# Attention scores and gate terms moved from the first sweep's epilogue to VectorE dot products in the second sweep, and degree counting moved from mask matmuls to a VectorE running count

A Trainium2 kernel in Tile, reviewed for correctness before it was run.

## The reference

~~~python
import numpy as np
import jax
import jax.numpy as jnp
def _softmax(x, axis=-1):
    return jax.nn.softmax(x, axis=axis)
def _gelu(x):
    return jax.nn.gelu(x, approximate=True)
def _silu(x):
    return jax.nn.silu(x)
def _sigmoid(x):
    return jax.nn.sigmoid(x)
def _layernorm(x, axis=-1, eps=1e-5):
    m = jnp.mean(x, axis=axis, keepdims=True)
    v = jnp.var(x, axis=axis, keepdims=True)
    return (x - m) / jnp.sqrt(v + eps)
def _scatter_add(tgt, idx, src, axis=0):
    return tgt.at[idx].add(src)
def _segment_sum(src, seg, n):
    return jax.ops.segment_sum(src, seg, n)
kernel_name = 'mk_adj_resnorm_d4_adj_512_a36b6e'
def setup_inputs(seed: int = 0):
    np.random.seed(seed)
    _w = jnp.asarray
    def _rec_inputs():
        import jax
        import jax.numpy as jnp
        _gk = jax.random.key(seed)
        x = -0.0002928 + 1 * jax.random.normal(jax.random.fold_in(_gk, 1), (2708, 512), jnp.float32)
        _w = (1.0 + jnp.arange(2708, dtype=jnp.float32)) ** -0.5
        _w = _w / _w.mean()
        _pij = jnp.clip(0.00590842 * _w[:, None] * _w[None, :], 0.0, 1.0)
        _a = jax.random.uniform(jax.random.fold_in(_gk, 2), (2708, 2708)) < _pij
        _a = jnp.logical_or(_a, jnp.swapaxes(_a, -1, -2))
        _a = jnp.logical_or(_a, jnp.eye(2708, dtype=bool))
        _af = _a.astype(jnp.float32)
        _af = _af * jax.random.uniform(jax.random.fold_in(_gk, 3), (2708, 2708), jnp.float32, 0.05, 5.41998)
        adj = _af
        return x, adj
    x, adj = _rec_inputs()
    def _L0_gnn_setup():
        import jax, jax.numpy as jnp
        import numpy as np
        N = 8192
        D = 512
        EPS = 1e-12
        key = jax.random.key(seed)
        k1, k2 = jax.random.split(key)
        cur = jax.random.normal(k1, (N, D), dtype=jnp.float32)
        incidence_m = jax.random.normal(k2, (N, N), dtype=jnp.float32)
        return {'cur': cur, 'incidence_m': incidence_m}
    _L0_gnn_all = _L0_gnn_setup()
    _L0_gnn_in = {k: v for k, v in _L0_gnn_all.items() if k in ()}
    del _L0_gnn_all
    def _L1_gnn_setup():
        import jax, jax.numpy as jnp
        import numpy as np
        N = 6144
        D_IN = 512
        D_OUT = 512
        DENSITY = 0.005
        key = jax.random.key(seed)
        ks = jax.random.split(key, 12)
        x = jax.random.normal(ks[0], (N, D_IN), dtype=jnp.float32)
        adj_a = (jax.random.uniform(ks[1], (N, N)) < DENSITY).astype(jnp.float32)
        adj_b = (jax.random.uniform(ks[2], (N, N)) < DENSITY).astype(jnp.float32)
        W_sa = jax.random.normal(ks[3], (D_IN, D_OUT), dtype=jnp.float32) * (1.414 / np.sqrt(D_IN + D_OUT))
        a_sa = jax.random.normal(ks[4], (1, 2 * D_OUT), dtype=jnp.float32) * (1.414 / np.sqrt(1 + 2 * D_OUT))
        stdv = 1.0 / np.sqrt(D_OUT)
        W_gcnb = jax.random.uniform(ks[5], (D_IN, D_OUT), minval=-stdv, maxval=stdv, dtype=jnp.float32)
        b_gcnb = jax.random.uniform(ks[6], (D_OUT,), minval=-stdv, maxval=stdv, dtype=jnp.float32)
        s = 1.0 / np.sqrt(2 * D_IN)
        Wa = jax.random.uniform(ks[7], (1, 2 * D_IN), minval=-s, maxval=s, dtype=jnp.float32)
        ba = jax.random.uniform(ks[8], (1,), minval=-s, maxval=s, dtype=jnp.float32)
        Wb = jax.random.uniform(ks[9], (1, 2 * D_IN), minval=-s, maxval=s, dtype=jnp.float32)
        bb = jax.random.uniform(ks[10], (1,), minval=-s, maxval=s, dtype=jnp.float32)
        return {'x': x, 'adj_a': adj_a, 'adj_b': adj_b, 'W_sa': W_sa, 'a_sa': a_sa, 'W_gcnb': W_gcnb, 'b_gcnb': b_gcnb, 'Wa': Wa, 'ba': ba, 'Wb': Wb, 'bb': bb}
    _L1_gnn_all = _L1_gnn_setup()
    _L1_gnn_in = {k: v for k, v in _L1_gnn_all.items() if k in ('W_sa', 'a_sa', 'W_gcnb', 'b_gcnb', 'Wa', 'ba', 'Wb', 'bb', )}
    del _L1_gnn_all
    def _L2_gnn_setup():
        import jax, jax.numpy as jnp
        import numpy as np
        N = 8192
        IN_F = 512
        OUT_F = 512
        N_NEI = 4
        key = jax.random.key(seed)
        kx, ka, kw = jax.random.split(key, 3)
        x = jax.random.normal(kx, (N, IN_F), dtype=jnp.float32)
        adj_norm = jax.random.normal(ka, (N, N), dtype=jnp.float32) / jnp.sqrt(N).astype(jnp.float32)
        kaiming_std = np.sqrt(2.0 / IN_F).astype(np.float32)
        weight = jax.random.normal(kw, (N_NEI, IN_F, OUT_F), dtype=jnp.float32) * kaiming_std
        return {'x': x, 'adj_norm': adj_norm, 'weight': weight}
    _L2_gnn_all = _L2_gnn_setup()
    _L2_gnn_in = {k: v for k, v in _L2_gnn_all.items() if k in ('weight', )}
    del _L2_gnn_all
    def _L3_gnn_setup():
        import jax, jax.numpy as jnp
        import numpy as np
        N = 16384
        D_IN = 512
        D_OUT = 512
        AVG_DEG = 32.0
        key = jax.random.key(seed)
        k1, k2, k3, k4 = jax.random.split(key, 4)
        p = AVG_DEG / N
        adjacency = (jax.random.uniform(k1, (N, N)) < p).astype(jnp.float32)
        adjacency = jnp.maximum(adjacency, adjacency.T)
        node_degree = jnp.sum(adjacency, axis=1, keepdims=True) + 1.0
        x = jax.random.normal(k2, (N, D_IN), dtype=jnp.float32)
        W = jax.random.normal(k3, (D_IN, D_OUT), dtype=jnp.float32) * (1.0 / np.sqrt(D_IN))
        b = jax.random.normal(k4, (D_OUT,), dtype=jnp.float32) * 0.01
        return {'x': x, 'adjacency': adjacency, 'node_degree': node_degree, 'W': W, 'b': b}
    _L3_gnn_all = _L3_gnn_setup()
    _L3_gnn_in = {k: v for k, v in _L3_gnn_all.items() if k in ('W', 'b', )}
    del _L3_gnn_all
    return {
        "x": x,
        "adj": adj,
        "L1_gnn_W_sa": _L1_gnn_in["W_sa"],
        "L1_gnn_a_sa": _L1_gnn_in["a_sa"],
        "L1_gnn_W_gcnb": _L1_gnn_in["W_gcnb"],
        "L1_gnn_b_gcnb": _L1_gnn_in["b_gcnb"],
        "L1_gnn_Wa": _L1_gnn_in["Wa"],
        "L1_gnn_ba": _L1_gnn_in["ba"],
        "L1_gnn_Wb": _L1_gnn_in["Wb"],
        "L1_gnn_bb": _L1_gnn_in["bb"],
        "L2_gnn_weight": _L2_gnn_in["weight"],
        "L3_gnn_W": _L3_gnn_in["W"],
        "L3_gnn_b": _L3_gnn_in["b"],
    }
def reference(x, adj, L1_gnn_W_sa, L1_gnn_a_sa, L1_gnn_W_gcnb, L1_gnn_b_gcnb, L1_gnn_Wa, L1_gnn_ba, L1_gnn_Wb, L1_gnn_bb, L2_gnn_weight, L3_gnn_W, L3_gnn_b):
    import jax
    import jax.numpy as jnp
    def _L0_gnn_ref(cur, incidence_m):
        import jax, jax.numpy as jnp
        import numpy as np
        N = 8192
        D = 512
        EPS = 1e-12
        mask = incidence_m > 0
        head = jax.lax.stop_gradient(mask.astype(incidence_m.dtype))
        head = head / jnp.maximum(jnp.sqrt(jnp.sum(head * head, axis=-1, keepdims=True)), EPS)
        inc = incidence_m + head
        edge_fea = inc @ cur
        edge_degree = jnp.sum(inc, axis=-1, keepdims=True)
        return edge_fea / edge_degree
    def _L1_gnn_ref(x, adj_a, adj_b, W_sa, a_sa, W_gcnb, b_gcnb, Wa, ba, Wb, bb):
        import jax, jax.numpy as jnp
        import numpy as np
        N = 6144
        D_IN = 512
        D_OUT = 512
        DENSITY = 0.005
        type_sum_a = adj_a @ x
        type_sum_b = adj_b @ x
        attn_a = jax.nn.sigmoid(jnp.concatenate([type_sum_a, x], axis=1) @ Wa.T + ba)
        attn_b = jax.nn.sigmoid(jnp.concatenate([type_sum_b, x], axis=1) @ Wb.T + bb)
        h = x @ W_sa
        Hd = h.shape[1]
        s_left = h @ a_sa[0, :Hd]
        s_right = h @ a_sa[0, Hd:]
        scores = s_left[:, None] + s_right[None, :]
        e = jnp.where(adj_a != 0, jnp.exp(-jax.nn.leaky_relu(scores, 0.01)), 0.0)
        attn = e / (jnp.sum(e, axis=1, keepdims=True) + 1e-05)
        x_a = attn @ h
        x_b = adj_b @ (x @ W_gcnb) + b_gcnb
        return jax.nn.sigmoid(attn_a * x_a + attn_b * x_b)
    def _L2_gnn_ref(x, adj_norm, weight):
        import jax, jax.numpy as jnp
        import numpy as np
        N = 8192
        IN_F = 512
        OUT_F = 512
        N_NEI = 4
        out = x @ weight[0]
        p = x
        for idx in range(1, N_NEI):
            p = adj_norm @ p
            out = out + p @ weight[idx]
        return out
    def _L3_gnn_ref(x, adjacency, node_degree, W, b):
        import jax, jax.numpy as jnp
        import numpy as np
        N = 16384
        D_IN = 512
        D_OUT = 512
        AVG_DEG = 32.0
        n = adjacency.shape[0]
        a_hat = adjacency + jnp.eye(n, dtype=adjacency.dtype)
        dinv = jax.lax.rsqrt(node_degree)
        a_norm = dinv * a_hat * dinv
        pooled = a_norm @ x + x
        return jax.nn.relu(pooled @ W + b)
    deg = jnp.maximum((adj != 0).astype(jnp.float32).sum(-1), 1.0)
    x = _layernorm(x + _L0_gnn_ref(x, adj), axis=-1)
    x = _layernorm(x + _L1_gnn_ref(x, adj, adj, L1_gnn_W_sa, L1_gnn_a_sa, L1_gnn_W_gcnb, L1_gnn_b_gcnb, L1_gnn_Wa, L1_gnn_ba, L1_gnn_Wb, L1_gnn_bb), axis=-1)
    x = _layernorm(x + _L2_gnn_ref(x, adj, L2_gnn_weight), axis=-1)
    x = _layernorm(x + _L3_gnn_ref(x, adj, deg[..., None], L3_gnn_W, L3_gnn_b), axis=-1)
    return x
~~~

## The kernel before

This version passed the check below.

~~~python
from contextlib import ExitStack
import concourse.bass as bass
import concourse.tile as tile
from concourse import mybir
from concourse._compat import with_exitstack
from concourse.masks import make_identity
F32 = mybir.dt.float32
BF = mybir.dt.bfloat16
AF = mybir.ActivationFunctionType
ALU = mybir.AluOpType
P = 128
EPS = 1e-5
NH = 1354
KT = 11
RANGES = [(0, 384), (384, 384), (768, 256), (1024, 330)]
RANGES0 = [(768, 256), (0, 384), (384, 384), (1024, 330)]
PLAIN = dict(P1=0, P7=1, P5=2, P6=3, P4=4, P3=5, P2=6)
FIRST = [("11", "B11", "a"), ("12", "B21", "a"), ("11", "B12", "b"), ("12", "B22", "b"),
         ("21", "B11", "c"), ("22", "B21", "c"), ("21", "B12", "d"), ("22", "B22", "d")]
STAT = dict(P1="B11", P7="T3", P5="T1", P6="T2", P2="B21", P4="T4", P3="B22")
MOV = dict(P1="11", P7="s3", P5="21", P6="11", P2="12", P4="22", P3="11")
RING = 42
START = 5.0
NTMP = 9
def wt(k):
    return min(P, NH - k * P) if k < KT else P
@with_exitstack
def gnn_kernel(ctx: ExitStack, tc: tile.TileContext, x, adjT, w_sa, a_sa, w_gcn, b_gcn, wab, bab, w_hop, w_out,
               b_out, out):
    nc = tc.nc
    N, D = x.shape
    NT = 2 * KT
    DC = D // P
    HD = D // 2
    assert N == 2 * NH and D == 512
    const = ctx.enter_context(tc.tile_pool(name="const", bufs=1))
    feat = ctx.enter_context(tc.tile_pool(name="feat", bufs=1))
    pool = ctx.enter_context(tc.tile_pool(name="pool", bufs=1))
    small = ctx.enter_context(tc.tile_pool(name="small", bufs=6))
    psum = ctx.enter_context(tc.tile_pool(name="psum", bufs=1, space=bass.MemoryType.PSUM))
    dram = ctx.enter_context(tc.tile_pool(name="dram", bufs=1, space=bass.MemoryType.DRAM))
    ident = const.tile([P, P], F32, name="ident")
    make_identity(nc, ident)
    ones_bf = const.tile([P, P], BF, name="ones_bf")
    nc.vector.memset(ones_bf, 1.0)
    ones_f = const.tile([P, 1], F32, name="ones_f")
    nc.vector.memset(ones_f, 1.0)
    neg_half = const.tile([P, 1], F32, name="neg_half")
    nc.vector.memset(neg_half, -0.5)
    neg_s = const.tile([P, NT], F32, name="neg_s")
    neg_s01 = const.tile([P, NT], F32, name="neg_s01")
    g_col = const.tile([P, NT], F32, name="g_col")
    nc.vector.memset(g_col, 0.0)
    gate_x = const.tile([P, NT, 2], F32, name="gate_x")
    gate = const.tile([P, NT, 2], F32, name="gate")
    rcol = const.tile([P, NT, 2], F32, name="rcol")
    rdeg = const.tile([P, NT], F32, name="rdeg")
    wab_sb = const.tile([P, 2 * DC, 2], F32, name="wab_sb")
    bab_sb = const.tile([P, 2], F32, name="bab_sb")
    vmat = const.tile([P, DC, 4], F32, name="vmat")
    def feature(nm):
        return [dram.tile([wt(t % KT), D], F32, name=f"{nm}{t}", tag=f"{nm}{t}") for t in range(NT)]
    X1, XB, X2, Y0, Y1, Y2, X3 = (feature(nm) for nm in ("X1_", "XB_", "X2_", "Y0_", "Y1_", "Y2_", "X3_"))
    X0 = [x[h * NH + k * P : h * NH + k * P + wt(k), :] for h in range(2) for k in range(KT)]
    OUT = [out[h * NH + k * P : h * NH + k * P + wt(k), :] for h in range(2) for k in range(KT)]
    X2T, X3T, SROW, DROW = ({(R0, h): dram.tile([c, w], F32, name=f"{nm}{R0}_{h}", tag=f"{nm}{R0}_{h}")
                             for R0, w in RANGES for h in range(2)}
                            for nm, c in (("X2T", D), ("X3T", D), ("SR", 2), ("DR", 1)))
    def bcast(src, n):
        return bass.AP(tensor=src.tensor, offset=src.offset, ap=[[0, P], [1, n]])
    def ring_tile(nm):
        return pool.tile([P, 384], F32, name=nm, tag="ring", bufs=RING)
    def tmp(nm):
        return pool.tile([P, 384], F32, name=nm, tag="tmp", bufs=NTMP)
    def trans(nm):
        return pool.tile([P, 384], F32, name=nm, tag="ring", bufs=RING)
    def nat(nm):
        return pool.tile([P, D], F32, name=nm, tag="nat", bufs=6)
    def mask_tile():
        return pool.tile([P, 384], BF, name="mask", tag="mask", bufs=6)
    def bank(nm, shape=None):
        return psum.tile(shape or [P, D], F32, name=nm, tag="x", bufs=8)
    events = []
    def at(pos, fn):
        events.append((pos, len(events), fn))
    X = {}
    def feat_tile(s, k):
        if k < KT:
            return feat.tile([P, HD], F32, name=f"{s}_{k}", tag=f"{s}_{k}")
        return feat.tile([P, HD], F32, name=f"{s}_{k}", tag=f"e{k}_0")
    EXT = {"T3": (1, 0), "T1": (1, 1), "T2": (2, 0), "B21": (2, 1), "T4": (3, 0), "B22": (3, 1)}
    ext = {}
    def ext_tile(s, k):
        if s == "B11":
            return feat.tile([P, HD], F32, name=f"eB{k}", tag=f"eB{k}")
        i, half = EXT[s]
        if (k, i) not in ext:
            ext[k, i] = feat.tile([P, D], F32, name=f"e{k}_{i}", tag=f"e{k}_{i}")
        return ext[k, i][:, half * HD : (half + 1) * HD]
    def load_w(src, k):
        ts = []
        for c in range(DC):
            t = feat.tile([P, D], F32, name=f"w{k}_{c}", tag=f"e{k}_{c}")
            nc.scalar.dma_start(out=t, in_=src[c * P : (c + 1) * P, :])
            ts.append(t)
        return ts
    def new_x(s, k):
        X[s, k] = feat_tile(s, k) if k < KT else ext_tile(s, k)
        return X[s, k]
    b12 = {}
    def x_sums(k):
        w = wt(k)
        b = b12.pop(k)
        b11, b22 = X["B11", k], X["B22", k]
        for d, i, j in (("T1", b, b11), ("T2", b22, "T1"), ("T3", b22, b)):
            j = X[j, k] if isinstance(j, str) else j
            o = b if d == "T3" and ("B12", k) in X else new_x(d, k)
            nc.vector.tensor_tensor(o[:w], i[:w], j[:w], ALU.subtract)
        X.pop(("B12", k), None)
    def x_last(k):
        w = wt(k)
        nc.vector.tensor_tensor(new_x("T4", k)[:w], X["B21", k][:w], X["T2", k][:w], ALU.subtract)
    def b12_tile(k):
        b12[k] = pool.tile([P, HD], F32, name="b12", tag="b12", bufs=4)
        return b12[k]
    def x_source(src, k):
        if k < KT:
            lo, hi = src[k], src[KT + k]
        else:
            e = (k - KT) * P
            lo, hi = src[0][e : e + P, :], src[0][HD + e : HD + e + P, :]
        return lo[:, :HD], lo[:, HD:], hi[:, :HD], hi[:, HD:]
    def x_load(src, k, s, eng):
        w = wt(k)
        q = x_source(src, k)[("B11", "B12", "B21", "B22").index(s)]
        t = b12_tile(k) if s == "B12" else new_x(s, k)
        eng.dma_start(out=t[:w], in_=q)
    def next_x(base, src, sums=0.95, halves=-0.25):
        q = nc.gpsimd
        for k in range(KT):
            f = k / KT
            if (k * P) < RANGES[-1][0]:
                at(base - 5.8 + f, lambda k=k: x_load(src, k, "B11", q))
                at(base - 1.85 + f, lambda k=k: x_load(src, k, "B22", q))
                at(base - 1.84 + f, lambda k=k: x_load(src, k, "B12", q))
                at(base - 1.55 + f, lambda k=k: x_sums(k))
                at(base - 0.85 + f, lambda k=k: x_load(src, k, "B21", q))
                at(base + 0.1 + f, lambda k=k: x_last(k))
            else:
                at(base + halves + 0.05 * (k - 8), lambda k=k: x_load(src, k, "B22", q))
                at(base + max(halves, 0.1) + 0.05 * (k - 8), lambda k=k: x_load(src, k, "B21", q))
                at(base + sums + 0.03 * (k - 8), lambda k=k: x_sums(k))
                at(base + sums + 0.4 + 0.03 * (k - 8), lambda k=k: x_last(k))
    def next_ext(base, src):
        for k in (KT, KT + 1):
            def go(k=k):
                ext.clear() if k == KT else None
                for s in ("B11",):
                    x_load([src], k, s, nc.scalar)
            at(base + 0.2, go)
            def rest(k=k):
                for s in ("B22", "B12", "B21"):
                    x_load([src], k, s, nc.scalar)
                x_sums(k)
                x_last(k)
            at(base + 1.05 + 0.2 * (k - KT), rest)
    def sweep(base, nk, ranges, prep=None, extra=None, done=None, evac=None, ext_src=None, lead=0.0, first=False,
              late=None, sums=False):
        A, spare = {}, {}
        for r, (R0, n) in enumerate(ranges):
            plain = first and r == 0
            pb = base + 7 * r - plain
            ph = PLAIN
            ks = range(nk)
            def load(ij, k, R0=R0, n=n, r=r, plain=plain):
                hi, hj = int(ij[0]) - 1, int(ij[1]) - 1
                w = wt(k)
                if plain and ij == "22" and k >= KT - 8:
                    i = k - (KT - 8)
                    if i % 2 == 0:
                        spare[i // 2] = feat.tile([P, D], F32, name="aw", tag=f"e{KT + 1}_{i // 2}")
                    t = spare[i // 2][:, i % 2 * HD : i % 2 * HD + n]
                else:
                    t = ring_tile("a" + ij)
                if k < KT:
                    j0 = hj * NH + k * P
                    src = adjT[j0 : j0 + w, hi * NH + R0 : hi * NH + R0 + n]
                else:
                    e = hj * HD + (k - KT) * P
                    src = ext_src[R0, hi][e : e + P, :]
                nc.sync.dma_start(out=t[:w, :n], in_=src)
                A[r, ij, k] = t
            def prepare(ij, k, r=r, R0=R0, n=n):
                prep(r, R0, n, int(ij[0]) - 1, int(ij[1]) - 1, k, A[r, ij, k])
            def comb(dst, a, b, op, k, n=n, r=r, R0=R0):
                w = wt(k)
                if dst == "s3":
                    A[r, "s3", k] = ring_tile("s3")
                nc.vector.tensor_tensor(A[r, dst, k][:w, :n], A[r, a, k][:w, :n], A[r, b, k][:w, :n], op)
                if sums and (dst, a) in (("21", "21"), ("11", "12")):
                    add_run(R0, int(dst == "21"), n, w, A[r, dst, k])
            when = {"11": (-1.0, 1.0), "21": (-0.4, 1.0), "22": (0.75, 0.8), "12": (3.2, 1.0)}
            cw = {"s3": 0.3, "s1": 1.25, "s2": 2.1, "s4": 4.3}
            pw = {ij: (p + 0.3, f) for ij, (p, f) in when.items()}
            if plain:
                when = {"11": (-4.0, 0.2), "12": (-3.8, 0.2), "21": (-2.4, 0.4), "22": (-1.6, 0.4)}
                pw = {"11": (-0.9, 0.6), "12": (-0.3, 0.6), "21": (3.3, 0.9), "22": (4.1, 0.9)}
            for ij in ("11", "21", "22", "12"):
                for k in ks:
                    p, f = when[ij]
                    at(pb + p - lead + f * k / nk, lambda ij=ij, k=k, load=load: load(ij, k))
                    if prep is not None and k < KT:
                        p, f = pw[ij]
                        at(pb + p + f * k / nk, lambda ij=ij, k=k, prepare=prepare: prepare(ij, k))
            for k in ks if not plain else ():
                f = 0.75 * k / nk
                at(pb + cw["s3"] + f, lambda k=k, comb=comb: comb("s3", "11", "21", ALU.subtract, k))
                at(pb + cw["s1"] + f, lambda k=k, comb=comb: comb("21", "21", "22", ALU.add, k))
                at(pb + cw["s2"] + f, lambda k=k, comb=comb: comb("11", "21", "11", ALU.subtract, k))
                at(pb + cw["s4"] + f, lambda k=k, comb=comb: comb("11", "12", "11", ALU.subtract, k))
            B = {}
            def step(p, k, k0, k1, B=B, n=n, r=r):
                home, start = {"P1": ("u", 1), "P6": ("u", 0), "P7": ("c", 1), "P4": ("c", 0), "P5": ("d", 1),
                               "P3": ("d", 0), "P2": ("a", 1)}[p]
                w = wt(k)
                for c in range(2):
                    if k == k0 and start:
                        B[home, c] = bank("acc" + home)
                    nc.tensor.matmul(B[home, c][:, :n], X[STAT[p], k][:w, c * P : (c + 1) * P],
                                     A[r, MOV[p], k][:w, :n], start=bool(start and k == k0), stop=k == k1,
                                     skip_group_check=True)
            def plain_step(i, k, B=B, n=n, r=r):
                ij, st, home = FIRST[i]
                w = wt(k)
                for c in range(2):
                    if k == 0 and i % 2 == 0:
                        B[home, c] = bank("acc" + home)
                    nc.tensor.matmul(B[home, c][:, :n], X[st, k][:w, c * P : (c + 1) * P], A[r, ij, k][:w, :n],
                                     start=i % 2 == 0 and k == 0, stop=i % 2 == 1 and k == nk - 1)
            if plain:
                for i in range(8):
                    for k in ks:
                        at(pb + i + k / nk, lambda i=i, k=k, step=plain_step: step(i, k))
            for p, i in ph.items() if not plain else ():
                order = list(ks)
                pos = {k: i + k / nk for k in ks}
                if p == "P1" and r == 0 and late is not None:
                    order = [k for k in ks if not 8 <= k < KT] + [8, 9, 10]
                    pos.update({k: i + j / nk for j, k in enumerate(order)})
                    pos.update({k: i + late + 0.05 * (k - 8) for k in (8, 9, 10)})
                for k in ks:
                    at(pb + pos[k], lambda p=p, k=k, step=step, o=order: step(p, k, o[0], o[-1]))
            T = {}
            C = {}
            def copy_out(nm, home, T=T, B=B, n=n):
                for c in range(2):
                    T[nm, c] = tmp(nm)
                    nc.scalar.copy(T[nm, c][:, :n], B[home, c][:, :n])
            def add(nm, t, other, h, e, T=T, B=B, C=C, n=n):
                for c in range(2):
                    o = B[other, c] if len(other) == 1 else T[other, c]
                    d = T[t, c] if nm == t else tmp(nm)
                    nc.vector.tensor_tensor(d[:, :n], T[t, c][:, :n], o[:, :n], ALU.add)
                    T[nm, c] = d
                    if h is not None:
                        C[h, 2 * e + c] = d
            e = 1.02
            if plain:
                def whole(home, h, e, C=C, B=B, n=n):
                    for c in range(2):
                        C[h, 2 * e + c] = tmp("C")
                        nc.scalar.copy(C[h, 2 * e + c][:, :n], B[home, c][:, :n])
                for i, (home, h, e) in enumerate((("a", 0, 0), ("b", 0, 1), ("c", 1, 0), ("d", 1, 1))):
                    at(pb + 2 * i + 2.02, lambda a=(home, h, e), f=whole: f(*a))
            else:
                at(pb + ph["P1"] + e + (late or 0 if r == 0 else 0), lambda f=copy_out: f("P1c", "u"))
                at(pb + ph["P7"] + e, lambda f=copy_out: f("W", "c"))
                at(pb + ph["P5"] + e, lambda f=add: f("W", "W", "d", None, None))
                at(pb + ph["P6"] + e, lambda f=copy_out: f("U2", "u"))
                at(pb + ph["P6"] + e + 0.02, lambda f=add: f("W", "W", "U2", 1, 1))
                at(pb + ph["P2"] + e, lambda f=add: f("P1c", "P1c", "a", 0, 0))
                at(pb + ph["P4"] + e, lambda f=add: f("C21", "U2", "c", 1, 0))
                at(pb + ph["P3"] + e, lambda f=add: f("U2", "U2", "d", 0, 1))
            if extra is not None:
                extra(pb, r, R0, n, A)
            for h in (1, 0):
                ts = list(range(R0 // P, (R0 + n + P - 1) // P))
                last = r == len(ranges) - 1
                p0 = pb + (5.15 if h else 7.12) if not plain else pb + (8.12 if h else 4.15)
                done(p0, 0.12 if last and not h else 0.3, last, R0, n, h, C,
                     [(h * KT + k, k * P - R0, wt(k)) for k in ts])
    def layernorm(dsts, y, w, on_scalar=False):
        st = small.tile([P, 6], F32, name="st")
        nc.vector.bn_stats(st[:w], y[:w])
        mv = small.tile([P, 2], F32, name="mv")
        nc.vector.bn_aggr(mv[:w], st[:w])
        rstd = small.tile([P, 2], F32, name="rstd")
        nc.vector.tensor_scalar(rstd[:w, 0:1], mv[:w, 1:2], EPS, None, ALU.add)
        nc.gpsimd.tensor_tensor(rstd[:w, 1:2], rstd[:w, 0:1], neg_half[:w], ALU.pow)
        if on_scalar:
            nc.vector.scalar_tensor_tensor(rstd[:w, 0:1], mv[:w, 0:1], -1.0, rstd[:w, 1:2], ALU.mult, ALU.mult)
        for d, c0, c1 in dsts:
            if on_scalar:
                nc.scalar.activation(d[:w], y[:w, c0:c1], AF.Identity, bias=rstd[:w, 0:1], scale=rstd[:w, 1:2])
                continue
            nc.vector.tensor_scalar(d[:w], y[:w, c0:c1], mv[:w, 0:1], rstd[:w, 1:2], ALU.subtract, ALU.mult)
    def targets(t, direct, nm):
        if direct:
            k = t % KT
            return [(new_x("B11", k), 0, HD), (b12_tile(k), HD, D)]
        o = nat(nm)
        return [(o, 0, D)]
    def store(dst, dsts, w):
        for d, c0, c1 in dsts:
            nc.gpsimd.dma_start(out=dst[:, c0:c1], in_=d[:w])
    def cols(dsts, c):
        for d, c0, c1 in dsts:
            if c0 <= c * P < c1:
                return d[:, c * P - c0 : (c + 1) * P - c0]
    def untranspose(C, h, lo, w):
        ps = bank("ps_n")
        for c in range(DC):
            nc.tensor.transpose(ps[:w, c * P : (c + 1) * P], C[h, c][:, lo : lo + w], ident)
        return ps
    def transposed(dsts, w):
        ps = bank("ps_t", [P, DC, P])
        for c in range(DC):
            nc.tensor.transpose(ps[:, c, :w], cols(dsts, c)[:w], ident[:w, :w])
        t = pool.tile([P, DC, P], F32, name="xT", tag="xT", bufs=2)
        nc.scalar.copy(t[:, :, :w], ps[:, :, :w])
        return t
    def dense(lhs, wts, w):
        ps = bank("ps_d")
        for c in range(DC):
            nc.tensor.matmul(ps[:w], lhs(c), wts[c], start=c == 0, stop=c == DC - 1)
        return ps
    def fetch(src, nm="ld"):
        t = nat(nm)
        nc.sync.dma_start(out=t[: src.shape[0]], in_=src)
        return t
    def store_T(dst, xT, lo, w):
        nc.gpsimd.dma_start(out=dst[:, lo : lo + w].rearrange("(c p) i -> p c i", p=P), in_=xT[:, :, :w])
    S = [28.0 * s for s in range(8)]
    row, run, rd = {}, {}, {}
    cnt = {}
    def tiles_of(R0, n):
        return list(range(R0 // P, (R0 + n + P - 1) // P))
    def count_load(R0, n, h, i):
        w = wt(i % KT)
        t = pool.tile([P, 384], F32, name="cl", tag="cl", bufs=4)
        j0 = (i // KT) * NH + (i % KT) * P
        nc.gpsimd.dma_start(out=t[:w, :n], in_=adjT[j0 : j0 + w, h * NH + R0 : h * NH + R0 + n])
        cnt[R0, h, i] = t
    def count_mask(R0, n, h, i, t=None, on_vector=False):
        w = wt(i % KT)
        t = cnt.pop((R0, h, i)) if t is None else t
        cnt[R0, h, i] = m = mask_tile()
        if on_vector:
            nc.vector.tensor_scalar(m[:w, :n], t[:w, :n], 0.0, None, ALU.is_gt)
        else:
            nc.scalar.activation(m[:w, :n], t[:w, :n], AF.Sign)
            nc.scalar.activation(m[:w, :n], m[:w, :n], AF.Relu)
    def count_tile(R0, n, h, i):
        w = wt(i % KT)
        m = cnt.pop((R0, h, i))
        if i == 0:
            cnt[h] = bank("cnt", [P, 4])
        for j, q in enumerate(tiles_of(R0, n)):
            wq = wt(q)
            nc.tensor.matmul(cnt[h][:wq, j : j + 1], m[:w, q * P - R0 : q * P - R0 + wq], ones_bf[:w, 0:1],
                             start=i == 0 and j == 0, stop=i == NT - 1, skip_group_check=True)
    def count_row(R0, n, h):
        ts = tiles_of(R0, n)
        r = small.tile([P, 2, 4], F32, name="r", bufs=2)
        ps = cnt.pop(h)
        if wt(ts[-1]) < P:
            nc.vector.memset(r[:, 0, :], 1.0)
        for j, q in enumerate(ts):
            nc.vector.tensor_scalar(r[: wt(q), 0, j : j + 1], ps[: wt(q), j : j + 1], 1.0, None, ALU.max)
        m = len(ts)
        nc.gpsimd.tensor_tensor(r[:, 1, :m], r[:, 0, :m], neg_half.to_broadcast([P, m]), ALU.pow)
        cnt[R0, h] = r
    def spread_row(R0, n, h):
        r = cnt.pop((R0, h))
        pr = bank("pr")
        for j, q in enumerate(tiles_of(R0, n)):
            w = wt(q)
            nc.tensor.transpose(pr[:, q * P - R0 : q * P - R0 + w], r[:w, 1, j : j + 1].to_broadcast([w, P]),
                                ident[:w, :w])
        row[R0, h] = ring_tile("row")
        nc.scalar.copy(row[R0, h][:, :n], pr[:, :n])
    def add_run(R0, h, n, w, t):
        if (R0, h) not in run:
            run[R0, h] = ring_tile("run")
            nc.vector.tensor_copy(run[R0, h][:, :n], t[:, :n])
        else:
            nc.vector.tensor_tensor(run[R0, h][:w, :n], run[R0, h][:w, :n], t[:w, :n], ALU.add)
    def prep0(r, R0, n, h, hj, k, a):
        w = wt(k)
        t = trans("s")
        nc.vector.scalar_tensor_tensor(t[:w, :n], a[:w, :n], 0.0, row[R0, h][:w, :n], ALU.is_gt, ALU.mult)
        nc.vector.tensor_tensor(a[:w, :n], a[:w, :n], t[:w, :n], ALU.add)
    def run_sums(R0, n, h, after, quarters=True):
        ps = bank("rs", [P, 4])
        t = run[R0, h] if h and quarters else run.pop((R0, h))
        if quarters and h == 0:
            o = run.pop((R0, 1))
            nc.vector.tensor_tensor(t[:, :n], t[:, :n], o[:, :n], ALU.add)
        ts = list(range(R0 // P, (R0 + n + P - 1) // P))
        for i, k in enumerate(ts):
            nc.tensor.matmul(ps[: wt(k), i : i + 1], t[:, k * P - R0 : k * P - R0 + wt(k)], ones_f, start=True,
                             stop=True)
        r = small.tile([P, 4], F32, name="rd", bufs=4)
        for i, k in enumerate(ts):
            after(r[: wt(k), i : i + 1], ps[: wt(k), i : i + 1], h * KT + k, wt(k))
            rd[h * KT + k] = r[:, i : i + 1]
    def extra0(pb, r, R0, n, A):
        if r == 0:
            for h, p, d in ((0, -3.7, 0.05), (1, 1.9, 0.055)):
                for i in range(NT):
                    a = lambda h=h, i=i: A[0, f"{h + 1}{i // KT + 1}", i % KT]
                    at(pb + p + d * (i - 2 * h), lambda h=h, i=i, a=a: count_mask(R0, n, h, i, a(), h == 0))
                    at(pb + p + d * i, lambda h=h, i=i: count_tile(R0, n, h, i))
                    at(pb + (1.7 if h == 0 else 4.8) + 0.06 * i,
                       lambda h=h, i=i, a=a: add_run(R0, h, n, wt(i % KT), a()))
                at(pb + p + d * 22, lambda h=h: count_row(R0, n, h))
                at(pb + p + d * 22 + 0.1 * h, lambda h=h: spread_row(R0, n, h))
        if r + 1 < len(RANGES0):
            R1, n1 = RANGES0[r + 1]
            for h, p, d in ((0, 1.0, 2.5), (1, 3.8, 2.5)) if r else ((0, 3.2, 2.2), (1, 5.4, 2.1)):
                for i in range(NT):
                    q = pb + p + d * i / NT
                    at(q - 0.7, lambda i=i, h=h: count_load(R1, n1, h, i))
                    at(q - 0.35, lambda i=i, h=h: count_mask(R1, n1, h, i))
                    at(q, lambda i=i, h=h: count_tile(R1, n1, h, i))
                at(pb + p + d, lambda h=h: count_row(R1, n1, h))
                at(pb + p + d + 0.15, lambda h=h: spread_row(R1, n1, h))
        def inverse(o, s, t, w):
            nc.vector.reciprocal(o, s)
        at(pb + (5.2 if r else 3.3), lambda: run_sums(R0, n, 0, inverse, r > 0))
        at(pb + (2.6 if r else 6.4), lambda: run_sums(R0, n, 1, inverse, r > 0))
    def done0(p0, dp, last, R0, n, h, C, tiles):
        for i, (t, lo, w) in enumerate(tiles):
            got = {}
            def a(t=t, got=got):
                got["x"] = fetch(X0[t])
            def b(t=t, lo=lo, w=w, got=got):
                ps = untranspose(C, h, lo, w)
                y = got["x"]
                nc.vector.scalar_tensor_tensor(y[:w], ps[:w], rd[t][:w], y[:w], ALU.mult, ALU.add)
                o = targets(t, last and not h, "o")
                layernorm(o, y, w, not last)
                store(X1[t], o, w)
                got["o"] = o
            def c(w=w, got=got):
                got["xT"] = transposed(got["o"], w)
            def d(t=t, lo=lo, w=w, got=got):
                ps = bank("pg", [P, 4])
                for c in range(DC):
                    nc.tensor.matmul(ps[:w], got["xT"][:, c, :w], vmat[:, c, :], start=c == 0, stop=c == DC - 1)
                q = slice(t, t + 1)
                nc.vector.tensor_scalar(neg_s[:w, q], ps[:w, 1:2], -1.0, None, ALU.mult)
                nc.vector.tensor_scalar(neg_s01[:w, q], ps[:w, 1:2], -0.01, None, ALU.mult)
                nc.vector.tensor_tensor(gate_x[:w, t, :], ps[:w, 2:4], bab_sb[:w], ALU.add)
                s = small.tile([P, 2], F32, name="s")
                nc.vector.tensor_copy(s[:w, 0:1], ps[:w, 0:1])
                nc.vector.tensor_scalar(s[:w, 1:2], ps[:w, 0:1], 0.01, None, ALU.mult)
                nc.vector.tensor_tensor(g_col[:w, q], s[:w, 0:1], s[:w, 1:2], ALU.max)
                nc.vector.tensor_tensor(rcol[:w, t, :], g_col[:w, q].to_broadcast([w, 2]), s[:w], ALU.subtract)
                for m in range(2):
                    nc.gpsimd.dma_start(out=SROW[R0, h][m : m + 1, lo : lo + w].rearrange("a i -> i a"),
                                        in_=rcol[:w, t, m : m + 1])
            p = p0 + dp * i
            at(p - 0.3, a)
            at(p, b)
            at(p + 0.5, c)
            at(p + 0.65, d)
    def start0():
        ws = load_w(w_sa, KT)
        nc.scalar.dma_start(out=wab_sb, in_=wab)
        nc.scalar.dma_start(out=bab_sb, in_=bcast(bab, 2))
        y = nat("vy")
        for n in range(2):
            v = nat("va")
            nc.scalar.dma_start(out=v, in_=bcast(a_sa[:, n * D : (n + 1) * D], D))
            for c in range(DC):
                nc.vector.scalar_tensor_tensor(y, ws[c], 1.0, v, ALU.mult, ALU.mult,
                                               accum_out=vmat[:, c, n : n + 1])
        for c in range(DC):
            nc.vector.tensor_copy(vmat[:, c, 2:4], wab_sb[:, DC + c, :])
    def x0_load(k, s):
        if s == "B12":
            X["B12", k] = b12[k] = X["T3", k] = feat_tile("T3", k)
            nc.sync.dma_start(out=b12[k][: wt(k)], in_=x_source(X0, k)[1])
        else:
            x_load(X0, k, s, nc.scalar if s == "B11" else nc.sync)
    for k in range(KT):
        f = k / KT
        at(-5.0 + f, lambda k=k: x0_load(k, "B11"))
        at(-4.5 + 0.3 * f, lambda k=k: x0_load(k, "B21"))
        at(-4.0 + 0.3 * f, lambda k=k: x0_load(k, "B12"))
        at(-3.0 + 0.3 * f, lambda k=k: x0_load(k, "B22"))
        at(6.2 + 0.9 * f, lambda k=k: x_sums(k))
        at(7.5 + f, lambda k=k: x_last(k))
    at(2.6, start0)
    sweep(S[0], KT, RANGES0, prep=prep0, extra=extra0, done=done0, first=True, sums=True)
    next_x(S[1], X1)
    W = {}
    vec = {}
    def start1():
        W[1] = load_w(w_gcn, KT)
        vec[1] = const.tile([P, D], F32, name="vec", tag="vec")
        nc.scalar.dma_start(out=vec[1], in_=bcast(b_gcn, D))
    at(S[1] - 1.0, start1)
    deg = {}
    def extra1(pb, r, R0, n, A):
        ts = list(range(R0 // P, (R0 + n + P - 1) // P))
        masks = {}
        def go(ij, k):
            h = int(ij[0]) - 1
            w = wt(k)
            m = mask_tile()
            nc.vector.tensor_scalar(m[:w, :n], A[r, ij, k][:w, :n], 0.0, None, ALU.not_equal)
            masks[ij, k] = m
        def tally(ij, k):
            h = int(ij[0]) - 1
            w = wt(k)
            m = masks.pop((ij, k))
            first = ij == "11" and k == 0
            if first:
                deg[r] = bank("deg", [P, 8])
            for i, q in enumerate(ts):
                wq = wt(q)
                nc.tensor.matmul(deg[r][:wq, 4 * h + i : 4 * h + i + 1], m[:w, q * P - R0 : q * P - R0 + wq],
                                 ones_bf[:w, 0:1], start=first and i == 0, stop=True, skip_group_check=True)
        for ij, p in (("11", -0.6), ("21", 0.05), ("22", 1.05), ("12", 3.6)):
            for k in range(KT):
                at(pb + p + 0.8 * k / KT, lambda ij=ij, k=k: go(ij, k))
                at(pb + p + 0.8 * k / KT + 0.12, lambda ij=ij, k=k: tally(ij, k))
        def end():
            for h in range(2):
                for i, q in enumerate(ts):
                    wq = wt(q)
                    o = rdeg[:wq, h * KT + q : h * KT + q + 1]
                    nc.vector.tensor_scalar(o, deg[r][:wq, 4 * h + i : 4 * h + i + 1], 1.0, None, ALU.max)
                    nc.vector.reciprocal(o, o)
                    nc.gpsimd.dma_start(out=DROW[R0, h][0:1, q * P - R0 : q * P - R0 + wq].rearrange("a i -> i a"),
                                        in_=o)
        at(pb + 5.0, end)
    def done1(p0, dp, last, R0, n, h, C, tiles):
        for i, (t, lo, w) in enumerate(tiles):
            def b(t=t, lo=lo, w=w):
                pz = bank("pz", [P, 2])
                for c in range(DC):
                    nc.tensor.matmul(pz[:w], C[h, c][:, lo : lo + w], wab_sb[:, c, :], start=c == 0,
                                     stop=c == DC - 1)
                nc.vector.tensor_tensor(gate[:w, t, :], pz[:w], gate_x[:w, t, :], ALU.add)
                nc.scalar.activation(gate[:w, t, :], gate[:w, t, :], AF.Sigmoid)
                px = dense(lambda c: C[h, c][:, lo : lo + w], W[1], w)
                y = nat("y")
                nc.vector.tensor_tensor(y[:w], px[:w], vec[1][:w], ALU.add)
                nc.scalar.mul(y[:w], y[:w], gate[:w, t, 1:2])
                nc.gpsimd.dma_start(out=XB[t], in_=y[:w])
            at(p0 + dp * i, b)
    sweep(S[1], KT, RANGES, extra=extra1, done=done1, late=0.85)
    eps_col = const.tile([P, NT], F32, name="eps_col")
    def start2():
        W[2] = load_w(w_sa, KT + 1)
        nc.scalar.activation(eps_col, g_col, AF.Exp)
        nc.vector.tensor_scalar(eps_col, eps_col, 1e-5, None, ALU.mult)
    at(S[2] - 1.9, start2)
    def start2b():
        W[3] = load_w(w_hop[3], KT)
    at(S[2] + 2.5, start2b)
    def prep2(r, R0, n, h, hj, k, a):
        w = wt(k)
        t = hj * KT + k
        e, f = trans("e"), trans("f")
        nc.scalar.activation(e[:w, :n], row[R0, h][0][:w, :n], AF.Exp, bias=neg_s[:w, t : t + 1])
        nc.scalar.activation(f[:w, :n], row[R0, h][1][:w, :n], AF.Exp, bias=neg_s01[:w, t : t + 1])
        nc.vector.tensor_tensor(e[:w, :n], e[:w, :n], f[:w, :n], ALU.min)
        nc.vector.scalar_tensor_tensor(a[:w, :n], a[:w, :n], 0.0, e[:w, :n], ALU.not_equal, ALU.mult)
    def extra2(pb, r, R0, n, A):
        def rows(h):
            row[R0, h] = [ring_tile("row") for _ in range(2)]
            for m in range(2):
                nc.sync.dma_start(out=row[R0, h][m][:, :n], in_=bcast(SROW[R0, h][m : m + 1, :], n))
        def share(o, s, t, w):
            nc.vector.tensor_tensor(o, s, eps_col[:w, t : t + 1], ALU.add)
            nc.vector.reciprocal(o, o)
            nc.vector.tensor_tensor(o, o, gate[:w, t, 0:1], ALU.mult)
        at(pb - 1.6, lambda: rows(0))
        at(pb - 1.0, lambda: rows(1))
        at(pb + 5.2, lambda: run_sums(R0, n, 0, share))
        at(pb + 2.6, lambda: run_sums(R0, n, 1, share))
    def done2(p0, dp, last, R0, n, h, C, tiles):
        gots = []
        for i, (t, lo, w) in enumerate(tiles):
            got = {}
            gots.append(got)
            def a(t=t, got=got):
                got["xb"] = fetch(XB[t])
            def b(t=t, lo=lo, w=w, got=got):
                px = dense(lambda c: C[h, c][:, lo : lo + w], W[2], w)
                y = got["xb"]
                nc.vector.scalar_tensor_tensor(y[:w], px[:w], rd[t][:w], y[:w], ALU.mult, ALU.add)
            def c(t=t, w=w, got=got):
                nc.scalar.activation(got["xb"][:w], got["xb"][:w], AF.Sigmoid)
            def d(t=t, w=w, got=got):
                got["x1"] = fetch(X1[t])
                y = got["x1"]
                nc.vector.tensor_tensor(y[:w], y[:w], got["xb"][:w], ALU.add)
                layernorm([(y, 0, D)], y, w)
                nc.gpsimd.dma_start(out=X2[t], in_=y[:w])
            def e(lo=lo, w=w, got=got):
                xT = transposed([(got["x1"], 0, D)], w)
                store_T(X2T[R0, h], xT, lo, w)
                got["xT"] = xT
            def f(t=t, w=w, got=got):
                ps = dense(lambda c: got["xT"][:, c, :w], W[3], w)
                o = targets(t, last and not h, "y0")
                for tl, c0, c1 in o:
                    nc.scalar.copy(tl[:w], ps[:w, c0:c1])
                store(Y0[t], o, w)
            m = len(tiles)
            g = min(dp, 0.28)
            p = p0 + g * i
            q = p0 + g * m + 0.02 + 0.04 * i
            at(p - 0.3, a)
            at(p, b)
            at(q, c)
            at(q + 0.1, d)
            at(q + 0.32 + 0.6 * dp * i, e)
            at(q + 0.5 + 0.6 * dp * i, f)
    sweep(S[2], KT, RANGES, prep=prep2, extra=extra2, done=done2, sums=True)
    def hop_done(dst):
        def done(p0, dp, last, R0, n, h, C, tiles):
            for i, (t, lo, w) in enumerate(tiles):
                def b(t=t, lo=lo, w=w):
                    ps = untranspose(C, h, lo, w)
                    o = targets(t, last and not h, "y")
                    for tl, c0, c1 in o:
                        nc.scalar.copy(tl[:w], ps[:w, c0:c1])
                    store(dst[t], o, w)
                at(p0 + dp * i, b)
        return done
    def done5(p0, dp, last, R0, n, h, C, tiles):
        for i, (t, lo, w) in enumerate(tiles):
            got = {}
            def a(t=t, got=got):
                got["x"] = fetch(X2[t])
            def b(t=t, lo=lo, w=w, got=got):
                ps = untranspose(C, h, lo, w)
                y = got["x"]
                nc.vector.tensor_tensor(y[:w], ps[:w], y[:w], ALU.add)
                o = targets(t, last and not h, "o")
                layernorm(o, y, w)
                store(X3[t], o, w)
                got["o"] = o
            def c(lo=lo, w=w, got=got):
                store_T(X3T[R0, h], transposed(got["o"], w), lo, w)
            p = p0 + dp * i
            at(p - 0.3, a)
            at(p, b)
            at(p + 0.5, c)
    for s, hop, src, done in ((3, 2, Y0, hop_done(Y1)), (4, 1, Y1, hop_done(Y2)), (5, 0, Y2, done5)):
        next_x(S[s], src, *((1.3, 0.3) if s == 3 else (0.95, -0.25)))
        next_ext(S[s], w_hop[hop])
        sweep(S[s], KT + 2, RANGES, done=done, ext_src=X2T, late=1.4 if s == 3 else 0.85)
    next_x(S[6], X3)
    def start6():
        W[6] = load_w(w_out, KT)
        vec[6] = const.tile([P, D], F32, name="vec", tag="vec")
        nc.scalar.dma_start(out=vec[6], in_=bcast(b_out, D))
    at(S[6] + 2.0, start6)
    def extra6(pb, r, R0, n, A):
        def rows(h):
            row[R0, h] = ring_tile("row")
            nc.sync.dma_start(out=row[R0, h][:, :n], in_=bcast(DROW[R0, h], n))
        for h in range(2):
            at(pb + 3.0, lambda h=h: rows(h))
    def done6(p0, dp, last, R0, n, h, C, tiles):
        def pre(c):
            t = trans("x3T")
            nc.sync.dma_start(out=t[:, :n], in_=X3T[R0, h][c * P : (c + 1) * P, :])
            y = C[h, c]
            nc.vector.tensor_tensor(y[:, :n], y[:, :n], t[:, :n], ALU.add)
            nc.vector.tensor_tensor(y[:, :n], y[:, :n], row[R0, h][:, :n], ALU.mult)
            nc.vector.tensor_tensor(y[:, :n], y[:, :n], t[:, :n], ALU.add)
        order = (2, 3, 0, 1)
        early = {(1, 2): -0.95, (1, 3): -0.9, (0, 2): -1.05, (0, 3): -1.0}
        for j, c in enumerate(order):
            at(p0 + early.get((h, c), 0.01 * j), lambda c=c: pre(c))
        for i, (t, lo, w) in enumerate(tiles):
            got = {}
            def a(t=t, got=got):
                got["x"] = fetch(X3[t])
            def b(t=t, lo=lo, w=w, got=got):
                px = dense(lambda c: C[h, c][:, lo : lo + w], W[6], w)
                y = nat("y")
                nc.vector.tensor_tensor(y[:w], px[:w], vec[6][:w], ALU.add)
                nc.vector.scalar_tensor_tensor(y[:w], y[:w], 0.0, got["x"][:w], ALU.max, ALU.add)
                layernorm([(y, 0, D)], y, w)
                nc.sync.dma_start(out=OUT[t], in_=y[:w])
            p = p0 + 0.2 + dp * i
            at(p - 0.3, a)
            at(p, b)
    sweep(S[6], KT, RANGES, extra=extra6, done=done6, late=0.85)
    strict = 0
    for p, _, fn in sorted(events, key=lambda e: e[:2]):
        fn()
        if p < START:
            strict = len(nc.cur_bb.bb.instructions)
    last = {}
    for n, i in enumerate(list(nc.cur_bb.bb.instructions)[:3 * strict]):
        if i.engine in last:
            tc.add_manual_dep(i, last[i.engine].name,
                              mybir.DependencyInfo(mybir.DependencyClass.NoSync, mybir.DependencyReason.DATA),
                              reason="order of the list")
        if n < strict:
            last[i.engine] = i
def kernel(x, adj, L1_gnn_W_sa, L1_gnn_a_sa, L1_gnn_W_gcnb, L1_gnn_b_gcnb, L1_gnn_Wa, L1_gnn_ba, L1_gnn_Wb,
           L1_gnn_bb, L2_gnn_weight, L3_gnn_W, L3_gnn_b):
    import numpy as np
    import concourse.bacc as bacc
    from concourse.bass_utils import run_bass_kernel_spmd
    def arr(v):
        return np.asarray(v)
    host = {
        "x": arr(x),
        "adjT": arr(adj).T,
        "w_sa": arr(L1_gnn_W_sa),
        "a_sa": arr(L1_gnn_a_sa),
        "w_gcn": arr(L1_gnn_W_gcnb),
        "b_gcn": arr(L1_gnn_b_gcnb).reshape(1, -1),
        "wab": np.stack([arr(L1_gnn_Wa).reshape(-1, P), arr(L1_gnn_Wb).reshape(-1, P)]).transpose(2, 1, 0),
        "bab": np.concatenate([arr(L1_gnn_ba), arr(L1_gnn_bb)]).reshape(1, 2),
        "w_hop": arr(L2_gnn_weight),
        "w_out": arr(L3_gnn_W),
        "b_out": arr(L3_gnn_b).reshape(1, -1),
    }
    nc = bacc.Bacc("TRN2", target_bir_lowering=False, num_devices=1)
    arrays, args = {}, []
    for name, a in host.items():
        a = np.ascontiguousarray(a)
        arrays[f"in_{name}"] = a
        args.append(nc.dram_tensor(f"in_{name}", a.shape, mybir.dt.from_np(a.dtype), kind="ExternalInput").ap())
    args.append(nc.dram_tensor("out_0", host["x"].shape, F32, kind="ExternalOutput").ap())
    with tile.TileContext(nc) as tc:
        gnn_kernel(tc, *args)
    r = run_bass_kernel_spmd(nc, [arrays], core_ids=[0])
    return r.results[0]["out_0"]
~~~

## The change

The change takes work off TensorE and out of the first layer's epilogue. The four per-node projections of X1 are now computed during sweep 1 as VectorE multiply-and-sum passes against projection vectors spread over all partitions, and one batched step per range and half derives `neg_s`, `gate_x`, `g_col` and the `SROW` rows. The degree count no longer builds bf16 masks and multiplies them by ones tile by tile. It adds `a != 0` into one running fp32 tile per half and reduces that tile over partitions with one short matmul per 128 columns.

~~~diff
--- before.py
+++ after.py
@@ -57,8 +57,10 @@
     rdeg = const.tile([P, NT], F32, name="rdeg")
     wab_sb = const.tile([P, 2 * DC, 2], F32, name="wab_sb")
     bab_sb = const.tile([P, 2], F32, name="bab_sb")
     vmat = const.tile([P, DC, 4], F32, name="vmat")
+    sc = const.tile([P, NT, 4], F32, name="sc")
+    nc.vector.memset(sc, 0.0)
     def feature(nm):
         return [dram.tile([wt(t % KT), D], F32, name=f"{nm}{t}", tag=f"{nm}{t}") for t in range(NT)]
     X1, XB, X2, Y0, Y1, Y2, X3 = (feature(nm) for nm in ("X1_", "XB_", "X2_", "Y0_", "Y1_", "Y2_", "X3_"))
     X0 = [x[h * NH + k * P : h * NH + k * P + wt(k), :] for h in range(2) for k in range(KT)]
@@ -342,8 +344,9 @@
         nc.gpsimd.dma_start(out=dst[:, lo : lo + w].rearrange("(c p) i -> p c i", p=P), in_=xT[:, :, :w])
     S = [28.0 * s for s in range(8)]
     row, run, rd = {}, {}, {}
     cnt = {}
+    V = {}
     def tiles_of(R0, n):
         return list(range(R0 // P, (R0 + n + P - 1) // P))
     def count_load(R0, n, h, i):
         w = wt(i % KT)
@@ -450,32 +453,11 @@
                 nc.vector.scalar_tensor_tensor(y[:w], ps[:w], rd[t][:w], y[:w], ALU.mult, ALU.add)
                 o = targets(t, last and not h, "o")
                 layernorm(o, y, w, not last)
                 store(X1[t], o, w)
-                got["o"] = o
-            def c(w=w, got=got):
-                got["xT"] = transposed(got["o"], w)
-            def d(t=t, lo=lo, w=w, got=got):
-                ps = bank("pg", [P, 4])
-                for c in range(DC):
-                    nc.tensor.matmul(ps[:w], got["xT"][:, c, :w], vmat[:, c, :], start=c == 0, stop=c == DC - 1)
-                q = slice(t, t + 1)
-                nc.vector.tensor_scalar(neg_s[:w, q], ps[:w, 1:2], -1.0, None, ALU.mult)
-                nc.vector.tensor_scalar(neg_s01[:w, q], ps[:w, 1:2], -0.01, None, ALU.mult)
-                nc.vector.tensor_tensor(gate_x[:w, t, :], ps[:w, 2:4], bab_sb[:w], ALU.add)
-                s = small.tile([P, 2], F32, name="s")
-                nc.vector.tensor_copy(s[:w, 0:1], ps[:w, 0:1])
-                nc.vector.tensor_scalar(s[:w, 1:2], ps[:w, 0:1], 0.01, None, ALU.mult)
-                nc.vector.tensor_tensor(g_col[:w, q], s[:w, 0:1], s[:w, 1:2], ALU.max)
-                nc.vector.tensor_tensor(rcol[:w, t, :], g_col[:w, q].to_broadcast([w, 2]), s[:w], ALU.subtract)
-                for m in range(2):
-                    nc.gpsimd.dma_start(out=SROW[R0, h][m : m + 1, lo : lo + w].rearrange("a i -> i a"),
-                                        in_=rcol[:w, t, m : m + 1])
             p = p0 + dp * i
             at(p - 0.3, a)
             at(p, b)
-            at(p + 0.5, c)
-            at(p + 0.65, d)
     def start0():
         ws = load_w(w_sa, KT)
         nc.scalar.dma_start(out=wab_sb, in_=wab)
         nc.scalar.dma_start(out=bab_sb, in_=bcast(bab, 2))
@@ -487,8 +469,14 @@
                 nc.vector.scalar_tensor_tensor(y, ws[c], 1.0, v, ALU.mult, ALU.mult,
                                                accum_out=vmat[:, c, n : n + 1])
         for c in range(DC):
             nc.vector.tensor_copy(vmat[:, c, 2:4], wab_sb[:, DC + c, :])
+    def spread_v(j):
+        ps = bank("pv")
+        for c in range(DC):
+            nc.tensor.transpose(ps[:, c * P : (c + 1) * P], vmat[:, c, j : j + 1].to_broadcast([P, P]), ident)
+        V[j] = feat.tile([P, D], F32, name=f"V{j}", tag=f"e{KT + 1}_{j}")
+        nc.scalar.copy(V[j], ps)
     def x0_load(k, s):
         if s == "B12":
             X["B12", k] = b12[k] = X["T3", k] = feat_tile("T3", k)
             nc.sync.dma_start(out=b12[k][: wt(k)], in_=x_source(X0, k)[1])
@@ -501,9 +489,11 @@
         at(-4.0 + 0.3 * f, lambda k=k: x0_load(k, "B12"))
         at(-3.0 + 0.3 * f, lambda k=k: x0_load(k, "B22"))
         at(6.2 + 0.9 * f, lambda k=k: x_sums(k))
         at(7.5 + f, lambda k=k: x_last(k))
-    at(2.6, start0)
+    at(9.3, start0)
+    for j in range(4):
+        at(11.2 + 0.4 * j, lambda j=j: spread_v(j))
     sweep(S[0], KT, RANGES0, prep=prep0, extra=extra0, done=done0, first=True, sums=True)
     next_x(S[1], X1)
     W = {}
     vec = {}
@@ -512,42 +502,70 @@
         vec[1] = const.tile([P, D], F32, name="vec", tag="vec")
         nc.scalar.dma_start(out=vec[1], in_=bcast(b_gcn, D))
     at(S[1] - 1.0, start1)
     deg = {}
+    def score(t, w, got):
+        x1 = got[t]
+        junk = nat("vy")
+        for j in range(4):
+            nc.vector.scalar_tensor_tensor(junk[:w], x1[:w], 1.0, V[j][:w], ALU.mult, ALU.mult,
+                                           accum_out=sc[:w, t, j : j + 1])
+    def scores_end(R0, h, ts):
+        q = slice(h * KT + ts[0], h * KT + ts[-1] + 1)
+        m = len(ts)
+        nc.vector.tensor_scalar(neg_s[:, q], sc[:, q, 1], -1.0, None, ALU.mult)
+        nc.vector.tensor_scalar(neg_s01[:, q], sc[:, q, 1], -0.01, None, ALU.mult)
+        for j in range(2):
+            nc.vector.tensor_scalar(gate_x[:, q, j], sc[:, q, 2 + j], bab_sb[:, j : j + 1], None, ALU.add)
+        s01 = small.tile([P, 4], F32, name="s01", bufs=2)
+        nc.vector.tensor_scalar(s01[:, :m], sc[:, q, 0], 0.01, None, ALU.mult)
+        nc.vector.tensor_tensor(g_col[:, q], sc[:, q, 0], s01[:, :m], ALU.max)
+        nc.vector.tensor_tensor(rcol[:, q, 0], g_col[:, q], sc[:, q, 0], ALU.subtract)
+        nc.vector.tensor_tensor(rcol[:, q, 1], g_col[:, q], s01[:, :m], ALU.subtract)
+        for k in ts:
+            for j in range(2):
+                nc.gpsimd.dma_start(out=SROW[R0, h][j : j + 1, k * P - R0 : k * P - R0 + wt(k)].rearrange("a i -> i a"),
+                                    in_=rcol[: wt(k), h * KT + k, j : j + 1])
+    got1 = {}
+    i = 0
+    for R0, n in RANGES:
+        for h in (1, 0):
+            for k in tiles_of(R0, n):
+                def go(t=h * KT + k):
+                    got1[t] = fetch(X1[t])
+                at(S[1] + 0.2 + i, go)
+                at(S[1] + 0.6 + i, lambda t=h * KT + k, w=wt(k): score(t, w, got1))
+                i += 1
+            at(S[1] + 0.62 + i - 1, lambda R0=R0, h=h, ts=tiles_of(R0, n): scores_end(R0, h, ts))
     def extra1(pb, r, R0, n, A):
-        ts = list(range(R0 // P, (R0 + n + P - 1) // P))
-        masks = {}
-        def go(ij, k):
-            h = int(ij[0]) - 1
-            w = wt(k)
-            m = mask_tile()
-            nc.vector.tensor_scalar(m[:w, :n], A[r, ij, k][:w, :n], 0.0, None, ALU.not_equal)
-            masks[ij, k] = m
+        ts = tiles_of(R0, n)
         def tally(ij, k):
             h = int(ij[0]) - 1
             w = wt(k)
-            m = masks.pop((ij, k))
-            first = ij == "11" and k == 0
-            if first:
-                deg[r] = bank("deg", [P, 8])
+            a = A[r, ij, k]
+            if (R0, h) not in deg:
+                deg[R0, h] = d = ring_tile("deg")
+                nc.vector.tensor_scalar(d[:w, :n], a[:w, :n], 0.0, None, ALU.not_equal)
+            else:
+                d = deg[R0, h]
+                nc.vector.scalar_tensor_tensor(d[:w, :n], a[:w, :n], 0.0, d[:w, :n], ALU.not_equal, ALU.add)
+        for ij, p in (("11", -0.6), ("21", 0.05), ("22", 1.05), ("12", 3.6)):
+            for k in range(KT):
+                at(pb + p + 0.8 * k / KT, lambda ij=ij, k=k: tally(ij, k))
+        def end(h):
+            d = deg.pop((R0, h))
+            ps = bank("ds", [P, 4])
             for i, q in enumerate(ts):
                 wq = wt(q)
-                nc.tensor.matmul(deg[r][:wq, 4 * h + i : 4 * h + i + 1], m[:w, q * P - R0 : q * P - R0 + wq],
-                                 ones_bf[:w, 0:1], start=first and i == 0, stop=True, skip_group_check=True)
-        for ij, p in (("11", -0.6), ("21", 0.05), ("22", 1.05), ("12", 3.6)):
-            for k in range(KT):
-                at(pb + p + 0.8 * k / KT, lambda ij=ij, k=k: go(ij, k))
-                at(pb + p + 0.8 * k / KT + 0.12, lambda ij=ij, k=k: tally(ij, k))
-        def end():
-            for h in range(2):
-                for i, q in enumerate(ts):
-                    wq = wt(q)
-                    o = rdeg[:wq, h * KT + q : h * KT + q + 1]
-                    nc.vector.tensor_scalar(o, deg[r][:wq, 4 * h + i : 4 * h + i + 1], 1.0, None, ALU.max)
-                    nc.vector.reciprocal(o, o)
-                    nc.gpsimd.dma_start(out=DROW[R0, h][0:1, q * P - R0 : q * P - R0 + wq].rearrange("a i -> i a"),
-                                        in_=o)
-        at(pb + 5.0, end)
+                nc.tensor.matmul(ps[:wq, i : i + 1], d[:, q * P - R0 : q * P - R0 + wq], ones_f, start=True, stop=True)
+            for i, q in enumerate(ts):
+                wq = wt(q)
+                o = rdeg[:wq, h * KT + q : h * KT + q + 1]
+                nc.vector.tensor_scalar(o, ps[:wq, i : i + 1], 1.0, None, ALU.max)
+                nc.vector.reciprocal(o, o)
+                nc.gpsimd.dma_start(out=DROW[R0, h][0:1, q * P - R0 : q * P - R0 + wq].rearrange("a i -> i a"), in_=o)
+        at(pb + 2.6, lambda: end(1))
+        at(pb + 5.2, lambda: end(0))
     def done1(p0, dp, last, R0, n, h, C, tiles):
         for i, (t, lo, w) in enumerate(tiles):
             def b(t=t, lo=lo, w=w):
                 pz = bank("pz", [P, 2])
~~~

## The check

The check is the build for the chip, then a run in the instruction-level simulator with its race detector on. The run must end, and the outputs must be finite and agree with the reference within bounds. The ways it can end:

A. it passes
B. a data race: two accesses to the same memory (SBUF, PSUM or DRAM) that nothing orders, a PSUM bank conflict among them
C. a semaphore race: a wait that different increments can meet, or an increment or clear that is not ordered with a wait and can change what the wait sees
D. deadlock or hang: instructions wait on each other for ever, whether the build finds the cycle, the simulator stops, or the run times out
E. NaN or inf turns up in an output or on the way
F. wrong values: finite, but they differ from the reference by more than the check allows
G. a read of memory that was never written or still holds another tile's data, or an access out of bounds
H. the build refuses the kernel: no space, an operand or instruction that the hardware rules do not allow, or a check of the builder such as low-precision accumulation
I. the chip stops the program with an error

## The review, before the run

**Order of producers and consumers (event positions).**
- `start0` now runs at 9.3. It fills `wab_sb`, `bab_sb` and `vmat`, and nothing left in `done0` reads them.
- `spread_v` runs at 11.2 to 12.4, and the first `score` at 28.6.
- The last X1 store of `done0` is at 28.36 (t = 8 to 10). Those tiles are fetched at 28.2 + 19 and later; the first fetches are t = 11 to 13, stored in range 1.
- `gate_x` is the tightest. `scores_end` for ranges 0 to 3 falls at 30.62/33.62, 36.62/39.62, 41.62/43.62 and 46.62/49.62 (h = 1/h = 0). `done1` reads at 33.15/35.12, 40.15/42.12, 47.15/49.12 and 54.15/56.12. Every write precedes its read.
- `g_col` is read by `eps_col` at 54.1, and `SROW` from 54.4. Both are complete by 49.62.

**Tags used again.**
- `V[j]` takes `e12_j`. The earlier `spare` tiles there hold A[0,"22"], last used by the plain steps near 7. The later `load_w(w_sa, KT + 1)` comes at 54.1, after the last score at 49.6.
- `e11` holds `ws` at 9.3 and `w_gcn` at 27.0, with no overlap.

**Slots in program order.**
- Ring, sweep 1, position about 1.3 to 1.5: 11 + 11 tiles of "11" and "21", up to 11 of "22", 5 to 8 `s3`, and 2 `deg`. That is about 40 of 42. The `deg` tiles are gone by 5.2, before sweep 2's rows arrive at 5.4 of the last range.
- `nat`: at most 3 or 4 of 6, counting `done0`'s last fetches, one X1 fetch, one `junk` and `done1`'s `y`.
- PSUM: at 2.6 the homes u, c and d hold 6 banks and `ds` makes 7 of 8. The old `deg` bank, held from -0.48 to 5.0, is gone. At `spread_v` there are c and d (4), one `cnt` and `pv`.
- The `strict` list shrinks, and its manual edges still point backwards in program order. No cycle appears.

**Degree count.** Each tally reads raw data: "11" by 0.13 (overwritten from 2.1), "21" by 0.78 (overwritten from 1.25). "22" and "12" are never overwritten. Each tally follows its own load. The first tally of each half is k = 0 with w = 128, so all partitions of `d` are written before `d[:, ...]` feeds the matmul. `end(1)` at 2.6 follows the "22" tallies (1.78), and `end(0)` at 5.2 follows "12" (4.33). Several `start=True` matmuls share a bank, but each column is a single group. As the Trainium skill's page on PSUM states, starting a group clears status bits, not data. `run_sums` already relies on this.

**Scores.** The transpose of `vmat[:, c, j : j + 1].to_broadcast([P, P])` puts element p of chunk c in column c·128 + p of every row, the form `spread_row` uses. `accum_out` overwrote unset `vmat` before, and `sc` is zeroed anyway. Zeroing also covers rows 74 to 127 of t = 10 and 21, which the full-height `scores_end` reads. The formulas match the old ones, `max(s, 0.01 s)` included. The row offsets into `SROW` equal the old `lo`. Loop variables are bound as defaults.

**Numerics.** The sums are fp32 over 512 terms, and the counts are exact small integers.

**Least trusted: SBUF space.** `feat` needs 97,280 bytes per partition and `pool` 109,568. With 32-byte padding, `const` grows from 4,096 to 4,448 (`sc` adds 352), and `small` falls from 960 to 832 (`s` goes, `s01` comes). The total rises from 211,904 to 212,128. The SBUF page of the Trainium skill gives about 208 KiB usable. About 700 bytes remain, enough unless the builder reserves more than that.

Engine rules look clean. VectorE inputs all start at partition 0, GpSimd gets no PSUM operand, and cross-engine accesses go through tiles that Tile orders.

Chances: A 86%, B 2%, C 1%, D 3%, E 1%, F 2%, G 1%, H 4%, I 0%.

Forecast: A

## The result

The version passed the check. It also gave the right result on a Trainium2 chip.

## Which parts matter

Each of these was run through the same check:

- the change without its part at lines 454 to 477 (from `got["o"] = o`) of the kernel before: read memory that it had not written, or went out of bounds ("RuntimeError: Attempt to read data for sbuf tensor vmat_93 (id: 19) accessed memory that's uninitialized")
- the change without its part at lines 516 to 549 (from `def extra1(pb, r, R0, n, A):`) of the kernel before: was refused by the build ("  line 739, in kernel: with tile.TileContext(nc) as tc:")

## Why

**Projection vectors.** The run with one part left out decides this place. `start0` moved from 2.6 to 9.3. The old consumer in `done0` multiplied by `vmat[:, c, :]` at `p + 0.65`. In the first range of sweep 0, `pb` is -1 and half 0 starts at `pb + 4.15` = 3.15, so that read falls at 3.8.

With lines 454 to 477 kept, the read stands before the write. The simulator reported "Attempt to read data for sbuf tensor vmat_93 (id: 19) accessed memory that's uninitialized". In the full change the only later readers are the four `spread_v` calls at 11.2 to 12.4, after 9.3.

**Scores before gates.** `scores_end` writes `gate_x`, `neg_s`, `g_col` and `SROW`. The closest pair is range 0, half 0: written at 28.62 + 5 = 33.62, read by `done1` at 35.12. `eps_col` reads `g_col` at 54.1 and the first `SROW` fetch is at 54.4, against a last write at 49.62. Had `scores_end` come after the `done1` of its tiles, that `done1` would have read `gate_x` before it was written (not run).

**Short tiles.** `wt(10)` is 74, but `scores_end` works at full height. `nc.vector.memset(sc, 0.0)` gives rows 74 to 127 of tiles 10 and 21 a value. Without it those rows would be read unwritten (not run).

**Degree count.** The first tally of each half is k = 0 with w = 128, so `tensor_scalar(d[:w, :n], ...)` sets all 128 rows before the matmul over `d[:, ...]`. Starting at k = 10 would have left 54 rows unset (not run).

The tallies also need raw adjacency. "11" is last tallied at `pb + 0.13` and overwritten from `pb + 2.1`. "21" is last tallied at `pb + 0.78` and overwritten from `pb + 1.25`. A later tally would have counted combined blocks and given wrong degrees (not run).

**Slots.** At about `pb + 1.48` the ring holds 11 "11", 11 "21", 11 "22", 5 `s3` and 2 `deg` tiles: 40 of `RING = 42`. `V[j]` uses tags `e12_j`, free since about position 7 and wanted again at 54.1, after the last score at 49.6.

**The second run.** It was refused by the build, and the printed line names only the `with` statement. Counting lines, that statement is 749 in the kernel before. Dropping the whole last hunk makes it 749 - 10 = 739, the number in the message; restoring only the old body of `extra1` would make it 772. So `score` and `scores_end` were missing too, and `gate_x`, `neg_s`, `neg_s01` and `SROW` had readers but no writer. A tile takes its slot at its first write, so a refusal fits, but the message does not give the reason.

**Not settled.** That run does not test the new degree count apart from the scores. Nothing shown measures the real slot peaks, the distance to the error bound, or speed.

## On a chip

The result says this version also gave the right values on a Trainium2 chip, so little is left open for these inputs; other inputs and any gain in time are not shown. One thing a chip run does test here is VectorE reading its own fresh output: the Trainium skill's page on VectorE perf modes says that without a semaphore such a read can be stale, and `scores_end` reads `sc` soon after `score` writes it, with Tile supplying the waits.

## The review in hindsight

The forecast of A was right. The step that decided it was listing each producer and consumer by event position: "`start0` now runs at 9.3 ... nothing left in `done0` reads them". The run that kept the old `done0` readers failed on exactly that `vmat` dependency, which confirms the point.

The table of `scores_end` against `done1` positions holds when recomputed, and so does the SBUF sum of 212,128 bytes. Naming space as the least trusted place was reasonable with about 700 bytes to spare, and the build accepted it.

The ring count of "about 40 of 42" was stated as a range of `s3` tiles rather than counted at one instant. Counted at `pb + 1.48`, it comes out as 40.

## What to carry to other kernels

When a setup step is moved later in a scheduled list, find every reader of what it writes and compare positions; an old reader left at a position before the moved write can read unwritten memory, as the `vmat` run shows. When per-tile work with row limits becomes one full-height step, check that the short tiles' remaining rows were given a value. Before drawing a conclusion from a run with a part left out, work out which lines were really missing, since a refusal may concern a different part of the change.
